# A change to a kernel

A Trainium2 kernel in raw Bass. Each change is traced through the code before it is run; then its result is given, and at the end why.

## The inputs

From the reference program:

~~~python
kernel_name = 'mk_seq_postln_d1_jaxref_r8_83b021'
~~~

The reference program's inputs, by name, type and shape:

~~~text
L0_attn_embeddings: float32 [8, 512, 128]
L0_attn_W_Q: float32 [128, 128]
L0_attn_W_K: float32 [128, 128]
L0_attn_W_V: float32 [128, 128]
L0_ffn_gate_w: float32 [128, 8]
L0_ffn_gate_b: float32 [8]
L0_ffn_w1: float32 [8, 128, 512]
L0_ffn_b1: float32 [8, 512]
L0_ffn_w2: float32 [8, 512, 128]
L0_ffn_b2: float32 [8, 128]
L0_ffn_ln_g: float32 [128]
L0_ffn_ln_b: float32 [128]
~~~

## The kernel

This version passes the check below. Parts that the changes do not touch are left out, as marked.

~~~python
from contextlib import ExitStack
import concourse.bass as bass
from concourse import mybir
F32 = mybir.dt.float32
F16 = mybir.dt.float16
BF16 = mybir.dt.bfloat16
I32 = mybir.dt.int32
U32 = mybir.dt.uint32
U8 = mybir.dt.uint8
ALU = mybir.AluOpType
ACT = mybir.ActivationFunctionType
AX = mybir.AxisListType
P = 128
GROUPS = (5, 3)
# ... lines 15 to 21 stand in the diff
MASKED = -1e30
RSQRT_MAGIC = float(0x5F3759DF)
def moe_block(nc, emb, W_Q, W_K, W_V, gate_w, gate_b, w1, b1, w2, b2, ln_g, ln_b, out):
    B, S, D = emb.shape
    E, _, F = w1.shape
    TB = S // P
    NT = B * TB
    N = NT * P
    FC = F // P
    TOPK = 2
    SCALE = float(D) ** -0.5
    G = len(GROUPS)
    assert D == P and TB == 4 and sum(GROUPS) == B and E == 8 and G == 2
    group_b0 = [sum(GROUPS[:g]) for g in range(G)]
    group_tiles = [nb * TB * TOPK + E - 1 for nb in GROUPS]
# ... lines 37 to 40 left out
    J = sum(group_tiles)
    MOST_TILES = max(group_tiles)
    BODIES = -(-J // UNROLL)
    LAST = J - (BODIES - 1) * UNROLL
    BOUND = group_first[1] // UNROLL
    BLOCKS = 2 * E - 1
    ROW = D + 2
    GATE, BACK = D, D + 1
# ... lines 49 to 51 left out
    with ctx:
        def sb(name, shape, dt=F32):
            return ctx.enter_context(nc.sbuf_tensor(name, shape, dt))
        def sem(name):
            return ctx.enter_context(nc.semaphore(name))
# ... lines 57 to 59 left out
        before = sb("before", [P, P], F16)
# ... lines 61 to 78 left out
        negmax = sb("negmax", [P, NT])
        rowsum = sb("rowsum", [P, NT])
# ... lines 81 to 87 left out
        rows = sb("rows", [P, TOPK, NT, ROW])
        gw = sb("gw", [P, E])
        gb = sb("gb", [P, E])
        lng = sb("lng", [P, D])
        lnb = sb("lnb", [P, D])
        logits = sb("logits", [P, TB, E])
        top = sb("top", [P, TB, E])
# ... lines 95 to 101 stand in the diff
        place = sb("place", [P, TB * E])
        picked_place = sb("picked_place", [P, TOPK, TB * E])
        slot_f = sb("slot_f", [P, TOPK * TB])
        slot_of = sb("slot_of", [P, B, TOPK * TB], U32)
        count = sb("count", [1, E])
# ... lines 107 to 111 left out
        skipped = sb("skipped", [1, MOST_TILES, E])
        passed_n = sb("passed_n", [1, MOST_TILES])
        skipped_n = sb("skipped_n", [1, MOST_TILES])
        pad_at = sb("pad_at", [1, G, E], I32)
# ... lines 116 to 121 stand in the diff
        b1_rows = sb("b1_rows", [E * FC, P])
        b1_cols = sb("b1_cols", [P, E * FC])
        bias_f = sb("bias_f", [LO + E, D])
# ... lines 125 to 131 stand in the diff
        h = sb("h", [P, RING, F])
        y = sb("y", [P, UNROLL, D])
        SETS = []
        for g, nb in enumerate(GROUPS):
            t0, m = group_b0[g] * TB, nb * TB // 2
            SETS += [(t0, t0 + m, g), (t0 + m, t0 + 2 * m, g)]
        pair = sb("pair", [P, TOPK, NT, D])
        sum_stats = sb("sum_stats", [P, NT, 6])
        sum_moments = sb("sum_moments", [P, NT, 2])
        sum_var, sum_tmp = sb("sum_var", [P, NT]), sb("sum_tmp", [P, NT])
        sum_rstd, sum_shift = sb("sum_rstd", [P, NT]), sb("sum_shift", [P, NT])
# ... lines 143 to 149 stand in the diff
        w_loaded = sem("w_loaded")
        gate_loaded, b1_loaded = sem("gate_loaded"), sem("b1_loaded")
        small_loaded = sem("small_loaded")
        x_loaded = [sem(f"x_loaded{b}") for b in range(B)]
        ew_loaded = sem("ew_loaded")
# ... lines 155 to 164 left out
        rstd_ready, rows_copied = sem("rstd_ready"), [sem(f"rows_copied{b}") for b in range(B)]
        logits_psum, logits_read = sem("logits_psum"), sem("logits_read")
        gap_ready, egap_ready = sem("gap_ready"), sem("egap_ready")
        both_ready = sem("both_ready")
        route_psum, route_read = sem("route_psum"), sem("route_read")
        dispatch_ready, numbers_ready = sem("dispatch_ready"), sem("numbers_ready")
        dispatched = [sem(f"dispatched{g}") for g in range(G)]
        padded_out = [sem(f"padded_out{g}") for g in range(G)]
        emptied = sem("emptied")
        bias_loaded, bias_ready = sem("bias_loaded"), sem("bias_ready")
# ... lines 175 to 181 stand in the diff
        y_returned = [sem(f"y_returned{s}") for s in range(UNROLL)]
        pair_loaded = [sem(f"pair_loaded{n}") for n in range(len(SETS))]
        added = [sem(f"added{n}") for n in range(len(SETS))]
        x1_ready = sem("x1_ready")
        moments_ready = [sem(f"moments_ready{n}") for n in range(len(SETS))]
# ... lines 187 to 193 stand in the diff
        def xn(t):
            return rows[:, 0, t, 0:D]
        def returns_of(g):
            end = group_first[g] + group_tiles[g]
            return [16 * len(range(s, end, UNROLL)) for s in range(UNROLL)]
        LOAD_AT = group_first[1] + 8
        ADD_AT = group_first[1] + 3
        FINAL_AT = group_first[1] + 8
        UNITS_A_TILE = 2
        EARLY_TILES, LATE_TILES = (SETS[n][1] - SETS[n][0] for n in (0, 2))
        LATE_ACT = LATE_TILES // 4 * 2
        NORM_AT = ((0, 0, FINAL_AT + 6), (1, 0, FINAL_AT + 11), (0, 1, FINAL_AT + 17))
        @block.sync
        def _(sp):
            emb_t = emb.rearrange("b (t p) d -> b p t d", p=P)
            def load_x(b):
                sp.dma_start(x[:, b * TB:(b + 1) * TB, :], emb_t[b]).then_inc(x_loaded[b], 16)
            def copy_rows(b):
                tiles = slice(b * TB, (b + 1) * TB)
                sp.wait_ge(xn_ready, b + 1)
                sp.dma_start(rows[:, 1, tiles, 0:D], rows[:, 0, tiles, 0:D]).then_inc(rows_copied[b], 16)
            def fill_pads(g, e, at):
                sp.dma_start(slots[bass.ds(at, P), :], empty[:, g * BLOCKS + e, :]).then_inc(padded_out[g], 16)
            def pad_rows(g):
                _, at = nc.values_load_multi_w_load_instructions(
                    pad_at[0:1, g, :], engines=[mybir.EngineType.SP], min_val=0, max_val=SLOTS - P,
                    skip_runtime_bounds_check_because="a region has room for a tile behind its last row")
                return at
            def tile_rows(first, n):
                _, at = nc.values_load_multi_w_load_instructions(
# ... lines 224 to 243 stand in the diff
            sp.dma_start(wv[:], W_V).then_inc(w_loaded, 16)
            load_x(1)
            sp.dma_start(b1_rows[:], b1.rearrange("e (c p) -> (e c) p", p=P)).then_inc(b1_loaded, 16)
            sp.dma_start(gw[:], gate_w).then_inc(gate_loaded, 16)
            sp.dma_start(gb[:], gate_b.rearrange("(a e) -> a e", a=1).broadcast_to([P, E])).then_inc(gate_loaded, 16)
            load_x(2)
            for r in (0, LO):
                sp.dma_start(bias_f[r:r + E, :], b2).then_inc(bias_loaded, 16)
            for b in range(3, B):
                load_x(b)
# ... lines 254 to 259 stand in the diff
            for g in range(G):
                first = region_0[g] + region[g] * E
                sp.dma_start(slots[first:first + (E - 1) * P, :].rearrange("(j p) w -> p j w", p=P),
                             empty[:, g * BLOCKS + E:(g + 1) * BLOCKS, :]).then_inc(emptied, 16)
            for b in range(group_b0[1]):
                copy_rows(b)
            copy_rows(group_b0[1])
# ... lines 267 to 274 stand in the diff
            sp.wait_ge(dispatched[0], 16 * TOPK * GROUPS[0] * TB)
            sp.wait_ge(padded_out[0], 16 * E)
            sp.wait_ge(emptied, 16 * G)
            for s, at in enumerate(tile_rows(0, UNROLL)):
                load_slots(s, at)
            copy_rows(rest[-1])
# ... lines 281 to 293 stand in the diff
                    load_slots(s, at[s])
                    if isinstance(i, int):
                        for n, (t0, t1, g) in enumerate(SETS):
                            if g == 0 and j == LOAD_AT + 2 * n:
                                if n == 0:
                                    for r, done in enumerate(returns_of(0)):
                                        sp.wait_ge(y_returned[r], done)
                                load_pair(n)
            with sp.Fori(1, BOUND - 1) as i:
                body(i)
            sp.wait_ge(numbers_ready, 2)
            for e, at in enumerate(pad_rows(1)):
                fill_pads(1, e, at)
            for i in range(BOUND - 1, BODIES):
                body(i)
            for r, done in enumerate(returns_of(1)):
                sp.wait_ge(y_returned[r], done)
# ... lines 311 to 314 left out
            for n, (t0, t1, _) in enumerate(SETS):
                sp.wait_ge(res_ready[n], (t1 - t0) // 2)
                sp.dma_start(out_p[:, t0:t1, :], pair[:, 1, t0:t1, :]).then_inc(stored, 16)
            sp.wait_ge(stored, 16 * len(SETS))
        @block.tensor
        def _(pe):
# ... lines 321 to 327 left out
            def project_g(b):
                pe.wait_ge(xT_ready, b + 1)
                nc.tensor.matmul(A0[:], mqk[:], xT[:], start=True, stop=True).then_inc(g_psum, 1)
# ... lines 331 to 370 left out
            def transpose_xn(b):
                pe.wait_ge(xn_ready, b + 1)
                if b:
                    pe.wait_ge(logits_read, b)
                    pe.wait_ge(route_read, b)
                else:
                    pe.wait_ge(b1_ready, 1)
                for t in range(TB):
                    m = nc.tensor.transpose(A1[:, t * P:(t + 1) * P], xn(b * TB + t), ident[:])
                m.then_inc(xnT_psum, 1)
            def gate(b):
                pe.wait_ge(xnT_ready, b + 1)
                if b == 0:
                    pe.wait_ge(gate_loaded, 32)
                for t in range(TB):
                    m = nc.tensor.matmul(A1[:, t * E:(t + 1) * E], xnT[:, t * P:(t + 1) * P], gw[:], start=True, stop=True)
                m.then_inc(logits_psum, 1)
            def prefix_sums(b):
                pe.wait_ge(both_ready, b + 1)
                where = prefix_psum
                nc.tensor.matmul(where, before[:], both[:, b % 2, :, :].rearrange("p t e -> p (t e)"), start=True, stop=False)
                for t in range(TB):
                    m = nc.tensor.matmul(where[:, (t + 1) * E:].rearrange("p (t e) -> p t e", e=E), ones_h[:],
                                         both[:, b % 2, t:t + 1, :].broadcast_to([P, TB - t, E]),
                                         start=False, stop=(t == TB - 1))
                m.then_inc(route_psum, 1)
            def step(b):
# ... lines 398 to 413 left out
                if b < B - 1:
                    scores(b + 1)
                if b:
                    gate(b - 1)
            pe.wait_ge(const_ready, FIRST_CONST)
            pe.wait_ge(w_loaded, 48)
            nc.tensor.transpose(A1[:, 0:P], wq[:], ident[:])
            nc.tensor.transpose(A1[:, P:2 * P], wk[:], ident[:]).then_inc(wT_psum, 1)
            transpose_x(0)
            pe.wait_ge(wT_ready, 1)
            nc.tensor.matmul(A1[:, 2 * P:3 * P], wqkT[:, 0:P], wqkT[:, P:2 * P], start=True, stop=True).then_inc(m_psum, 1)
            pe.wait_ge(m_ready, 1)
            project_g(0)
            project_v(0)
            scores(0)
            pe.wait_ge(b1_loaded, 16)
# ... lines 430 to 439 stand in the diff
            pe.wait_ge(v_ready, B)
            pe.wait_ge(pT_ready, B * UNITS)
            pe.wait_ge(attn_read, B)
            def transpose_slots(i, s):
                pe.wait_ge(slot_loaded[s], i * 16 + 16)
                if not isinstance(i, int) or i or s > 1:
                    pe.wait_ge(slotT_ready, i * UNROLL + (s - 1))
                nc.tensor.transpose(psT[s % 2][:, 0:P], slot_x[:, s, 0:D], ident[:]).then_inc(slotT_psum, 1)
            def one_hot(e):
# ... lines 449 to 458 stand in the diff
                if not isinstance(j, int) or j > 1:
                    pe.wait_ge(y_ready, j - 1)
                o = psY[s % 2][:, 0:D]
                nc.tensor.matmul(o, one_hot(e), bias[:], start=True, stop=False)
                for c in range(FC):
                    w2_c = w2_all[:].bitcast(U8)[:, 4 * c * D:][:, bass.ds(e[0], 4 * D)].bitcast(F32)
                    m = nc.tensor.matmul(o, h[:, s % RING, c * P:(c + 1) * P], w2_c, start=False, stop=(c == FC - 1))
                m.then_inc(y_psum, 1)
            def expert_numbers(first, n):
                _, e = nc.values_load_multi_w_load_instructions(expert_of[0:1, bass.ds(first, n)],
                                                                engines=[mybir.EngineType.PE], min_val=0, max_val=E - 1,
                                                                skip_runtime_bounds_check_because="table_link() computes 0 .. E - 1")
                return [(pe.snap(k * (4 * FC * D)), pe.snap(k * (2 * P))) for k in e]
            def body(i, first=False, last=False):
                tiles = LAST if last else UNROLL
                e = expert_numbers(i * UNROLL, tiles + LAG)
                for s in range(tiles):
                    if s + AHEAD < tiles:
# ... lines 477 to 488 stand in the diff
            body(0, first=True)
            with pe.Fori(1, BOUND) as i:
                body(i)
            pe.wait_ge(numbers_ready, 2)
            with pe.Fori(BOUND, BODIES - 1) as i:
                body(i)
            body(BODIES - 1, last=True)
            e = expert_numbers(J, LAG)
            for s in range(LAG):
                contract(J - LAG + s, (J - LAG + s) % UNROLL, e[s])
        @block.scalar
        def _(act):
            def copy_g(b):
                act.wait_ge(g_psum, b + 1)
                nc.scalar.activation(gT[:], A0[:], ACT.Copy).then_inc(g_ready, 1)
            def copy_v(b):
                act.wait_ge(v_psum, b + 1)
                nc.scalar.activation(v[:].rearrange("p t d -> p (t d)"), A0[:], ACT.Copy).then_inc(v_ready, 1)
            def copy_xnT(b):
                act.wait_ge(xnT_psum, b + 1)
                nc.scalar.activation(xnT[:], A1[:], ACT.Copy).then_inc(xnT_ready, 1)
            def copy_probsT(b, u):
                act.wait_ge(pT_psum, b * UNITS + (u + 1))
                a, n = OFF[UNIT[u][0]], OFF[UNIT[u][-1] + 1] - OFF[UNIT[u][0]]
                nc.scalar.activation(probsT[:, a:a + n], (T0, T1, T0)[u][:, 0:n], ACT.Copy).then_inc(pT_ready, 1)
            def normalise_x(b):
                act.wait_ge(rstd_ready, b + 1)
                for t in range(TB):
                    m = nc.scalar.activation(xn(b * TB + t), z[:, t, :], ACT.Identity, bias=shift[:, t:t + 1], scale=rstd[:, t:t + 1])
                m.then_inc(xn_ready, 1)
            def exponentials(b):
                for u in range(UNITS):
                    act.wait_ge(negmax_ready, b * UNITS + (u + 1))
                    for i in UNIT[u]:
                        col = slice(b * TB + i, b * TB + i + 1)
                        m = nc.scalar.activation(probs[:, OFF[i]:OFF[i + 1]], score[i], ACT.Exp,
                                                 bias=negmax[:, col], accum_out=rowsum[:, col])
                    m.then_inc(probs_ready, 1)
# ... lines 527 to 536 stand in the diff
                copy_probsT(b, 0)
                copy_probsT(b, 1)
# ... lines 539 to 545 stand in the diff
                if b < B - 1:
                    copy_v(b + 1)
                if b:
                    copy_xnT(b - 1)
                if b < B - 1:
                    exponentials(b + 1)
            act.wait_ge(ones_ready, 1)
            nc.scalar.activation(egap[:, 0:1], ones[:, 0:1], ACT.Exp)
            act.wait_ge(wT_psum, 1)
            nc.scalar.activation(wqkT[:], A1[:, 0:2 * P], ACT.Copy).then_inc(wT_ready, 1)
            act.wait_ge(m_psum, 1)
            nc.scalar.activation(mqk[:], A1[:, 2 * P:3 * P], ACT.Copy, scale=SCALE).then_inc(m_ready, 1)
            copy_xT(0)
            copy_g(0)
            copy_v(0)
# ... lines 561 to 579 stand in the diff
                t0 = SETS[n][0]
                act.wait_ge(moments_ready[n], second + 1)
                for t in range(t0 + first, t0 + end, 2):
                    for k in (t, t + 1):
# ... lines 584 to 603 stand in the diff
                body(i, last=(i == BODIES - 1))
            for n, second, at in NORM_AT:
                done = max(0, min(2 * (J - at), EARLY_TILES))
                if done < EARLY_TILES:
                    normalise(n, second, done, EARLY_TILES)
            normalise(1, 1, 0, EARLY_TILES)
            normalise(2, 0, 0, LATE_TILES)
            normalise(3, 0, 0, LATE_TILES)
            normalise(2, 1, 0, LATE_TILES)
            normalise(3, 1, 0, LATE_ACT)
        @block.vector
        def _(dve):
# ... lines 616 to 622 left out
            def residual(b):
                dve.wait_ge(attn_psum, b + 1)
                vec.reciprocal(rinv[:], rowsum[:, b * TB:(b + 1) * TB])
                dve.drain()
# ... lines 627 to 647 left out
            def norm_and_choose(b, norm=True, choose=True):
# ... lines 649 to 654 left out
                if choose:
                    dve.wait_ge(logits_psum, b)
                    vec.tensor_tensor(logits[:], A1[:, 0:TB * E].rearrange("p (t e) -> p t e", t=TB),
                                      gb[:].rearrange("p (a e) -> p a e", a=1).broadcast_to([P, TB, E]), ALU.add).then_inc(logits_read, 1)
                dve.drain()
# ... lines 660 to 665 left out
                dve.drain()
# ... lines 667 to 673 left out
                dve.drain()
# ... lines 675 to 681 left out
                if norm:
                    dve.drain()
                    rsqrt_step(1, rstd[:], var[:], square[:])
                if choose:
                    if not norm:
                        dve.drain()
                    vec.tensor_tensor(both[:, buf, 0:TB, :], chosen[:, buf, 0, :, :], chosen[:, buf, 1, :, :], ALU.add).then_inc(both_ready, 1)
                if norm:
                    for i in range(2, 8):
                        dve.drain()
                        rsqrt_step(i, rstd[:], var[:], square[:])
                    dve.drain()
                    vec.scalar_tensor_tensor(out=shift[:].rearrange("p (t a) -> p t a", a=1), in0=moments[:, :, 0:1], scalar=-1.0,
                                             in1=rstd[:].rearrange("p (t a) -> p t a", a=1), op0=ALU.mult, op1=ALU.mult).then_inc(rstd_ready, 1)
            ROUTE_LINKS = 4
            def route_link(b, q):
                g = 0 if b < group_b0[1] else 1
                tiles, buf = slice(b * TB, (b + 1) * TB), b % 2
                so_far = first_place[:, g, :] if b == group_b0[g] else running[:, buf, :]
                if q == 0:
                    dve.wait_ge(route_psum, b + 1)
                    vec.tensor_tensor(place[:].rearrange("p (t e) -> p t e", e=E),
                                      prefix_psum[:, 0:TB * E].rearrange("p (t e) -> p t e", e=E),
                                      so_far.rearrange("p (a e) -> p a e", a=1).broadcast_to([P, TB, E]), ALU.add)
                    vec.tensor_tensor(running[:, 1 - buf, :], prefix_psum[:, TB * E:], so_far, ALU.add).then_inc(route_read, 1)
# ... lines 707 to 720 stand in the diff
                done = running[0:1, (group_b0[g] + GROUPS[g]) % 2, :]
                by_tile = "p (a e) -> p a e"
                if q == 0:
                    vec.tensor_tensor(count[:], done, first_place[0:1, g, :], ALU.subtract)
                    vec.tensor_copy(pad_at[:, g, :], done)
                elif q == 1:
                    vec.tensor_scalar(padded_i[:], count[:], float(P - 1), None, ALU.add)
                elif q == 2:
                    vec.tensor_scalar(padded_i[:], padded_i[:], -P, None, ALU.bitwise_and)
                elif q == 3:
                    vec.tensor_copy(padded[:], padded_i[:])
                elif q == 4:
                    vec.tensor_tensor_scan(ends[:], ones[0:1, :], padded[:], 0.0, ALU.mult, ALU.add)
                    vec.tensor_scalar(skip[:], padded[:], -1.0, float(region[g]), ALU.mult, ALU.add)
                elif q == 5:
                    vec.tensor_tensor(passed[:, 0:nt, :],
                                      tile_start[:, 0:nt].rearrange("p (t a) -> p t a", a=1).broadcast_to([1, nt, E]),
                                      ends[:].rearrange(by_tile, a=1).broadcast_to([1, nt, E]), ALU.is_ge)
                elif q == 6:
                    vec.tensor_reduce(passed_n[:, 0:nt], passed[:, 0:nt, :], AX.X, ALU.add)
                    vec.tensor_tensor(skipped[:, 0:nt, :], passed[:, 0:nt, :],
                                      skip[:].rearrange(by_tile, a=1).broadcast_to([1, nt, E]), ALU.mult)
                else:
                    vec.tensor_scalar(expert_of[:, LAG + j0:LAG + j0 + nt], passed_n[:, 0:nt], float(E - 1), None, ALU.min)
                    vec.tensor_reduce(skipped_n[:, 0:nt], skipped[:, 0:nt, :], AX.X, ALU.add)
                    dve.drain()
                    vec.tensor_tensor(row_of[:, j0:j0 + nt], skipped_n[:, 0:nt], tile_row[:, g, 0:nt], ALU.add).then_inc(numbers_ready, 1)
            def step(b):
                if b > 1:
                    for q in range(ROUTE_LINKS):
                        route_link(b - 2, q)
                        dve.drain()
                    if b - 2 == group_b0[1] - 1:
                        for q in range(TABLE_LINKS):
                            table_link(0, q)
                            dve.drain()
# ... lines 757 to 760 left out
            def split_biases():
                dve.wait_ge(bias_loaded, 32)
                low = slice(LO, LO + E)
                vec.tensor_scalar(bias_f[low, :], bias_f[low, :], BSCALE, None, ALU.mult).then_inc(bias_ready, 1)
                vec.tensor_scalar(bias[0:E, :], bias_f[0:E, :], BSCALE, None, ALU.mult).then_inc(bias_ready, 1)
# ... lines 766 to 774 left out
            vec.tensor_copy(b1_cols[:], A1[:, 0:E * FC]).then_inc(b1_ready, 1)
            step(0)
            dve.wait_ge(gate_loaded, 32)
            dve.wait_ge(const_ready, NCONST)
            step(1)
# ... lines 780 to 790 stand in the diff
                vec.tensor_copy(slot_back[:, bass.ds(j, 1)], slot_x[:, s % UNROLL, BACK:ROW])
            def weigh(i, s):
                dve.wait_ge(y_psum, i * UNROLL + (s + 1))
                if not isinstance(i, int) or i:
                    dve.wait_ge(y_returned[s], i * 16)
                vec.tensor_scalar(y[:, s, :], psY[s % 2][:, 0:D], slot_x[:, s, GATE:GATE + 1], None, ALU.mult).then_inc(y_ready, 1)
            def set_stats(n, first, end):
                t0 = SETS[n][0]
                for t in range(t0 + first, t0 + end):
                    vec.bn_stats(sum_stats[:, t, :], pair[:, 0, t, :])
            def set_moments(n):
                t0, t1, _ = SETS[n]
                for t in range(t0, t1):
                    vec.bn_aggr(sum_moments[:, t, :], sum_stats[:, t, :])
            def set_rstd(n, third):
                t0, t1, _ = SETS[n]
                rstd_, var_, tmp_ = sum_rstd[:, t0:t1], sum_var[:, t0:t1], sum_tmp[:, t0:t1]
                one = "p (t a) -> p t a"
                if third == 0:
                    vec.tensor_scalar(var_.rearrange(one, a=1), sum_moments[:, t0:t1, 1:2], EPS, None, ALU.add)
                    dve.drain()
                for q in ((0, 1), (2, 3, 4), (5, 6, 7))[third]:
                    rsqrt_step(q, rstd_, var_, tmp_)
                    dve.drain()
                if third == 2:
                    vec.scalar_tensor_tensor(out=sum_shift[:, t0:t1].rearrange(one, a=1), in0=sum_moments[:, t0:t1, 0:1],
                                             scalar=-1.0, in1=sum_rstd[:, t0:t1].rearrange(one, a=1),
                                             op0=ALU.mult, op1=ALU.mult).then_inc(moments_ready[n], 1)
            def times_ln_g(n, first, end):
                t0 = SETS[n][0]
                z_ = pair[:, 1, t0 + first:t0 + end, :]
                vec.tensor_tensor(z_, z_, lng[:].rearrange("p (a d) -> p a d", a=1).broadcast_to([P, end - first, D]), ALU.mult)
            def plus_residual(n, first, end):
                t0 = SETS[n][0]
                tiles = slice(t0 + first, t0 + end)
                vec.tensor_tensor(pair[:, 0, tiles, :], pair[:, 1, tiles, :], rows[:, 0, tiles, 0:D], ALU.add)
            HEAD, REST = 9, 13
            EARLY_UNITS = 2 * (HEAD + REST)
            def early_unit(u):
                second = u >= 2 * HEAD
                n, q = divmod(u - 2 * HEAD, REST) if second else divmod(u, HEAD)
                half = EARLY_TILES // 2
                dve.drain()
                if second and q < 4:
                    first, end = ((0, half), (half, EARLY_TILES))[q % 2]
# ... lines 836 to 853 left out
            def moments_of(n):
                set_stats(n, 0, LATE_TILES)
                dve.drain()
                set_moments(n)
                dve.drain()
                for third in range(3):
                    set_rstd(n, third)
            def gain_and_residual(n):
                dve.wait_ge(normed[n], LATE_TILES // 2)
                times_ln_g(n, 0, LATE_TILES)
                dve.drain()
                plus_residual(n, 0, LATE_TILES)
                dve.drain()
            def late_sets():
                dve.drain()
                dve.wait_ge(pair_loaded[2], 16 * TOPK)
                t0, t1, _ = SETS[2]
                vec.tensor_tensor(pair[:, 0, t0:t1, :], pair[:, 0, t0:t1, :], pair[:, 1, t0:t1, :], ALU.add)
                dve.drain()
# ... lines 873 to 880 left out
                dve.drain()
                t0, t1, _ = SETS[3]
                for t in range(t0 + LATE_ACT, t1):
                    m = vec.tensor_scalar(pair[:, 1, t, :], pair[:, 0, t, :], sum_rstd[:, t:t + 1], sum_shift[:, t:t + 1],
                                          ALU.mult, ALU.add)
                m.then_inc(res_ready[3], (LATE_TILES - LATE_ACT) // 2)
            def body(i, first=False, last=False):
                for s in range(LAST if last else UNROLL):
                    if not last or s + AHEAD < LAST:
                        copy_slots(i * UNROLL + s + AHEAD, s + AHEAD)
                    if s >= LAG:
# ... lines 892 to 902 stand in the diff
                    if isinstance(i, int):
                        for k in range(UNITS_A_TILE):
                            u = (i * UNROLL + s - FINAL_AT) * UNITS_A_TILE + k
                            if 0 <= u < EARLY_UNITS:
# ... lines 907 to 912 stand in the diff
                body(i)
            for i in range(BOUND, BODIES):
                body(i, last=(i == BODIES - 1))
            for j in range(J - LAG, J):
                weigh(j // UNROLL, j % UNROLL)
# ... lines 918 to 921 left out
        def _(pool):
            made = sem("made")
            paused = sem("paused")
            g_ = nc.gpsimd
            g_.memset(ident[:], 0.0).then_inc(made, 1)
            g_.memset(mask[:], 0.0).then_inc(made, 1)
            pool.wait_ge(made, 2)
            g_.affine_select(out=ident[:], in_=ident[:], compare_op=ALU.not_equal, fill=1.0, base=0,
                             pattern=[[-1, P]], channel_multiplier=1).then_inc(const_ready, 1)
            g_.affine_select(out=mask[:], in_=mask[:], compare_op=ALU.is_ge, fill=MASKED, base=0,
                             pattern=[[-1, P]], channel_multiplier=1).then_inc(const_ready, 1)
            g_.memset(before[:], 1.0).then_inc(const_ready, 1)
            pool.wait_ge(const_ready, 3)
            g_.tensor_copy(ident_b[:], ident[:]).then_inc(const_ready, 1)
            g_.affine_select(out=before[:], in_=before[:], compare_op=ALU.is_gt, fill=0.0, base=0,
                             pattern=[[1, P]], channel_multiplier=-1).then_inc(const_ready, 1)
            g_.memset(ones_h[:], 1.0).then_inc(const_ready, 1)
            small = dict(channel_multiplier=0, allow_small_or_imprecise_dtypes=True)
            g_.iota(expert_id[:], [[1, E]], base=0, **small).then_inc(const_ready, 1)
            g_.iota(tile_start[:], [[P, MOST_TILES]], base=0, **small).then_inc(const_ready, 1)
            for k in range(G):
# ... lines 943 to 950 stand in the diff
            g_.memset(by_expert[:], 0.0).then_inc(made, 1)
            pool.wait_ge(made, 6)
            g_.iota(empty[:, :, BACK], [[P, G * BLOCKS]], base=TOPK * N, channel_multiplier=1,
                    allow_small_or_imprecise_dtypes=True).then_inc(const_ready, 1)
            hot = by_expert[:].rearrange("p (e m) -> p e m", e=E)
            g_.affine_select(out=hot, in_=hot, compare_op=ALU.not_equal, fill=1.0 / BSCALE, base=0,
                             pattern=[[-1, E], [0, P]], channel_multiplier=1).then_inc(made, 1)
            pool.wait_ge(made, 7)
            g_.affine_select(out=hot, in_=hot, compare_op=ALU.not_equal, fill=1.0 / BSCALE, base=-LO,
                             pattern=[[-1, E], [0, P]], channel_multiplier=1).then_inc(const_ready, 1)
            def dispatch(b, t):
                for k in range(TOPK):
                    g_.memset(pause_out[:], 0.0).then_inc(paused, 1)
                    pool.wait_ge(paused, (b * TB + t) * TOPK + k + 1)
                    c = k * TB + t
                    g_.indirect_dma_start(slots, bass.IndirectOffsetOnAxis(ap=slot_of[:, b, c:c + 1], axis=0),
                                          rows[:, k, b * TB + t, :], None).then_inc(dispatched[0 if b < group_b0[1] else 1], 16)
            def give_back(j):
                pool.wait_ge(y_ready, j + 1)
                g_.indirect_dma_start(returned, bass.IndirectOffsetOnAxis(ap=slot_back[:, j:j + 1], axis=0),
                                      y[:, j % UNROLL, :], None).then_inc(y_returned[j % UNROLL], 16)
            def add_ln_b(g):
                pool.wait_ge(dispatched[g], 16 * TOPK * GROUPS[g] * TB)
# ... lines 974 to 977 left out
            def add_pair(n):
                t0, t1, _ = SETS[n]
                pool.wait_ge(pair_loaded[n], 16 * TOPK)
                g_.tensor_tensor(pair[:, 0, t0:t1, :], pair[:, 0, t0:t1, :], pair[:, 1, t0:t1, :], ALU.add).then_inc(added[n], 1)
            for b in range(B - 2):
                pool.wait_ge(dispatch_ready, b + 1)
# ... lines 984 to 988 left out
            for b in range(B - 2, B):
                pool.wait_ge(dispatch_ready, b + 1)
# ... lines 991 to 1023 left out
~~~

## The check

Each version is built for the chip and then run in the instruction-level simulator with its race detector on. The run must end, and the outputs must be finite and agree with the reference within bounds. A version can fail by a data race, a semaphore race, a deadlock, NaN or inf, wrong values, a read of memory that it has not written, or a refusal by the build. The simulator fills memory that was never written with NaN and refuses most reads of bytes that still belong to an earlier tile.

## Change 1, to the kernel above

~~~diff
--- before.py
+++ after.py
@@ -15,7 +15,7 @@
 UNROLL = 8
 LAG = 3
 AHEAD = 2
-PAUSE = 480
+PAUSE = 200
 TEMPERATURE = 0.9
 EPS = 1e-5
 BSCALE = 64.0
@@ -95,7 +95,6 @@
         topi = sb("topi", [P, TB, E], U32)
         gap = sb("gap", [P, NT])
         egap = sb("egap", [P, NT])
-        p1 = sb("p1", [P, TB])
         chosen = sb("chosen", [P, 2, TOPK, TB, E], F16)
         both = sb("both", [P, 2, TB + 1, E], F16)
         running = sb("running", [P, 2, E])
@@ -116,6 +115,7 @@
         expert_of = sb("expert_of", [1, LAG + J + 2], I32)
         row_of = sb("row_of", [1, J], I32)
         empty = sb("empty", [P, G * BLOCKS, ROW])
+        w1_all = sb("w1_all", [P, E, F])
         w2_all = sb("w2_all", [P, E * FC * D])
         by_expert = sb("by_expert", [P, E * P], F16)
         LO = 32
@@ -125,7 +125,7 @@
         bias_t = sb("bias_t", [LO + E, D], F16)
         bias = sb("bias", [P, D], F16)
         RING = 4
-        w1_now = sb("w1_now", [P, UNROLL, F])
+        w1_now = sb("w1_now", [P, RING, F])
         slot_x = sb("slot_x", [P, UNROLL, ROW])
         slot_back = sb("slot_back", [P, J], U32)
         slot_xT = sb("slot_xT", [P, RING, P])
@@ -143,7 +143,7 @@
         bank = [ctx.enter_context(nc.psum_tensor(f"bank{i}", [P, 512], F32)) for i in range(8)]
         A0, A1, S01, S2, S3, T0, T1, O = bank
         score = [S01[:, 0:P], S01[:, P:3 * P], S2[:, 0:3 * P], S3[:, 0:4 * P]]
-        psT, psH, psY = (A0, O), (S01, S2, S3, A1), (T0, T1)
+        psT, psH, psY = (A0, O), (S01, S2, S3, S01, S2, S3, S01, S2), (T0, T1)
         prefix_psum = A1[:, P:P + (TB + 1) * E]
         const_ready = sem("const_ready")
         ones_ready = sem("ones_ready")
@@ -175,7 +175,7 @@
         b1_psum, b1_ready = sem("b1_psum"), sem("b1_ready")
         slot_loaded = [sem(f"slot_loaded{s}") for s in range(UNROLL)]
         wait_held = sem("wait_held")
-        w1_loaded = [sem(f"w1_loaded{s}") for s in range(UNROLL)]
+        w1_ready = sem("w1_ready")
         slotT_psum, slotT_ready = sem("slotT_psum"), sem("slotT_ready")
         h_psum, h_ready = sem("h_psum"), sem("h_ready")
         y_psum, y_ready = sem("y_psum"), sem("y_ready")
@@ -187,7 +187,7 @@
         normed = [sem(f"normed{n}") for n in range(len(SETS))]
         res_ready = [sem(f"res_ready{n}") for n in range(len(SETS))]
         stored = sem("stored")
-        NCONST, FIRST_CONST = 15, 4
+        NCONST, FIRST_CONST = 14 + len(SETS), 4
         UNITS = 3
         UNIT = [(0, 1), (2,), (3,)]
         block = ctx.enter_context(nc.Block())
@@ -224,20 +224,13 @@
                     row_of[0:1, bass.ds(first, n)], engines=[mybir.EngineType.SP], min_val=0, max_val=SLOTS - P,
                     skip_runtime_bounds_check_because="table_link() computes a tile's first row")
                 return at
-            def tile_experts(first, n):
-                _, e = nc.values_load_multi_w_load_instructions(
-                    expert_of[0:1, bass.ds(LAG + first, n)], engines=[mybir.EngineType.SP], min_val=0, max_val=E - 1,
-                    skip_runtime_bounds_check_because="table_link() computes 0 .. E - 1")
-                return e
-            def load_w1(s, e):
-                sp.dma_start(w1_now[:, s, :], w1[bass.ds(e, 1)].rearrange("a p f -> (a p) f")).then_inc(w1_loaded[s], 16)
             def load_slots(s, at):
                 sp.dma_start(slot_x[:, s, :], slots[bass.ds(at, P), :]).then_inc(slot_loaded[s], 16)
             def load_pair(n):
                 t0, t1, _ = SETS[n]
                 for k in range(TOPK):
                     sp.dma_start(pair[:, k, t0:t1, :],
-                                 returned[k * N + t0 * P:k * N + t1 * P, :].rearrange("(t p) d -> p t d", p=P)).then_inc(pair_loaded[n], 16)
+                                 returned[k * N + t0 * P:k * N + t1 * P, :].rearrange("(p t) d -> p t d", p=P)).then_inc(pair_loaded[n], 16)
             load_x(0)
             sp.dma_start(wq[:], W_Q).then_inc(w_loaded, 16)
             sp.dma_start(wk[:], W_K).then_inc(w_loaded, 16)
@@ -254,6 +247,7 @@
             for row, src in ((lng, ln_g), (lnb, ln_b)):
                 sp.dma_start(row[:], src.rearrange("(a e) -> a e", a=1).broadcast_to([P, D])).then_inc(small_loaded, 16)
             for e in range(E):
+                sp.dma_start(w1_all[:, e, :], w1[e]).then_inc(ew_loaded, 16)
                 sp.dma_start(w2_all[:, e * FC * D:(e + 1) * FC * D].rearrange("p (c d) -> p c d", c=FC),
                              w2[e].rearrange("(c p) d -> p c d", p=P)).then_inc(ew_loaded, 16)
             sp.wait_ge(const_ready, NCONST)
@@ -267,8 +261,6 @@
             sp.wait_ge(numbers_ready, 1)
             for e, at in enumerate(pad_rows(0)):
                 fill_pads(0, e, at)
-            for s, e in enumerate(tile_experts(0, UNROLL)):
-                load_w1(s, e)
             rest = list(range(group_b0[1] + 1, B))
             for b in rest[:-1]:
                 copy_rows(b)
@@ -281,13 +273,11 @@
             def body(i, pads=False):
                 if isinstance(i, int) and i == BOUND:
                     sp.wait_ge(numbers_ready, 2)
-                tiles = LAST if isinstance(i, int) and i == BODIES - 1 else UNROLL
-                at, e = tile_rows(i * UNROLL, tiles), tile_experts(i * UNROLL, tiles)
+                at = tile_rows(i * UNROLL, LAST if isinstance(i, int) and i == BODIES - 1 else UNROLL)
                 for s in range(len(at)):
                     j = i * UNROLL + s
                     sp.wait_ge(y_ready, j - (UNROLL - 1))
                     sp.sem_inc(wait_held, 1)
-                    load_w1(s, e[s])
                     if isinstance(i, int) and j == group_first[1]:
                         sp.wait_ge(dispatched[1], 16 * TOPK * GROUPS[1] * TB)
                         sp.wait_ge(padded_out[1], 16 * E)
@@ -430,10 +420,7 @@
             nc.tensor.transpose(A1[:, 0:E * FC], b1_rows[:], ident[0:E * FC, 0:E * FC]).then_inc(b1_psum, 1)
             for b in range(B):
                 step(b)
-            prefix_sums(B - 2)
-            transpose_xn(B - 1)
-            gate(B - 1)
-            pe.wait_ge(ew_loaded, 16 * E)
+            pe.wait_ge(ew_loaded, 16 * 2 * E)
             pe.wait_ge(const_ready, NCONST)
             pe.wait_ge(bias_ready, 5)
             pe.wait_ge(numbers_ready, 1)
@@ -449,10 +436,12 @@
                 return by_expert[:].bitcast(U8)[:, bass.ds(e[1], 2 * P)].bitcast(F16)
             def expand(i, s):
                 pe.wait_ge(slotT_ready, i * UNROLL + (s + 1))
-                pe.wait_ge(w1_loaded[s], i * 16 + 16)
+                pe.wait_ge(w1_ready, i * UNROLL + (s + 1))
+                if not isinstance(i, int) or i or s > 1:
+                    pe.wait_ge(h_ready, i * UNROLL + (s - 1))
                 for c in range(FC):
-                    o, cols = psH[s % RING][:, c * P:(c + 1) * P], slice(c * P, (c + 1) * P)
-                    m = nc.tensor.matmul(o, w1_now[:, s, cols], slot_xT[:, s % RING, :], start=True, stop=True)
+                    o, cols = psH[s][:, c * P:(c + 1) * P], slice(c * P, (c + 1) * P)
+                    m = nc.tensor.matmul(o, w1_now[:, s % RING, cols], slot_xT[:, s % RING, :], start=True, stop=True)
                 m.then_inc(h_psum, 1)
             def contract(j, s, e):
                 pe.wait_ge(h_ready, j + 1)
@@ -477,12 +466,16 @@
                         transpose_slots(i, s + AHEAD)
                     elif not last:
                         transpose_slots(i + 1, s + AHEAD - UNROLL)
-                    if first and s == LAG:
-                        pe.wait_ge(route_read, B)
                     if not first or s >= LAG:
                         contract(i * UNROLL + s - LAG, (s - LAG) % UNROLL, e[s])
                     expand(i, s)
+                    if first and s == 0:
+                        prefix_sums(B - 2)
                     if first and s == 1:
+                        transpose_xn(B - 1)
+                    if first and s == 2:
+                        gate(B - 1)
+                    if first and s == 4:
                         prefix_sums(B - 1)
             for s in range(AHEAD):
                 transpose_slots(0, s)
@@ -527,10 +520,10 @@
             def copy_xT(b):
                 act.wait_ge(xT_psum, b + 1)
                 nc.scalar.activation(xT[:], A0[:], ACT.Copy).then_inc(xT_ready, 1)
-            def gate_exp(b):
+            def gate_tanh(b):
                 tiles = slice(b * TB, (b + 1) * TB)
                 act.wait_ge(gap_ready, b + 1)
-                nc.scalar.activation(egap[:, tiles], gap[:, tiles], ACT.Exp, scale=1.0 / TEMPERATURE).then_inc(egap_ready, 1)
+                nc.scalar.activation(egap[:, tiles], gap[:, tiles], ACT.Tanh, scale=0.5 / TEMPERATURE).then_inc(egap_ready, 1)
             def step(b):
                 if b < B - 1:
                     copy_xT(b + 1)
@@ -539,7 +532,7 @@
                 if b < B - 1:
                     copy_g(b + 1)
                 if b > 1:
-                    gate_exp(b - 2)
+                    gate_tanh(b - 2)
                 copy_probsT(b, 2)
                 if b:
                     normalise_x(b - 1)
@@ -561,19 +554,19 @@
             exponentials(0)
             for b in range(B):
                 step(b)
-            normalise_x(B - 1)
-            copy_xnT(B - 1)
-            gate_exp(B - 2)
             def expert_numbers(first, n):
                 _, e = nc.values_load_multi_w_load_instructions(expert_of[0:1, bass.ds(first, n)],
                                                                 engines=[mybir.EngineType.Activation], min_val=0, max_val=E - 1,
                                                                 skip_runtime_bounds_check_because="table_link() computes 0 .. E - 1")
                 return e
+            def take_w1(s, e):
+                nc.scalar.activation(w1_now[:, s % RING, :], w1_all[:, bass.ds(e, 1), :].rearrange("p a f -> p (a f)"),
+                                     ACT.Copy).then_inc(w1_ready, 1)
             def gelu(j, s, first):
                 act.wait_ge(h_psum, j + 1)
                 for c in range(FC):
                     cols = slice(c * P, (c + 1) * P)
-                    m = nc.scalar.activation(h[:, s % RING, cols], psH[s % RING][:, cols], ACT.Gelu,
+                    m = nc.scalar.activation(h[:, s % RING, cols], psH[s][:, cols], ACT.Gelu,
                                              bias=b1_cols[:, c:][:, bass.ds(first, 1)])
                 m.then_inc(h_ready, 1)
             def normalise(n, second, first, end):
@@ -584,20 +577,32 @@
                         m = nc.scalar.activation(pair[:, 1, k, :], pair[:, 0, k, :], ACT.Identity,
                                                  bias=sum_shift[:, k:k + 1], scale=sum_rstd[:, k:k + 1])
                     m.then_inc(res_ready[n] if second else normed[n], 1)
-            def body(i, last=False):
+            def body(i, first=False, last=False):
                 tiles = LAST if last else UNROLL
-                e = expert_numbers(i * UNROLL + LAG, tiles)
+                n = tiles if last else tiles + AHEAD
+                e = expert_numbers(i * UNROLL + LAG, n)
                 for s in range(tiles):
+                    if s + AHEAD < n:
+                        take_w1(s + AHEAD, e[s + AHEAD])
                     gelu(i * UNROLL + s, s, act.snap(e[s] * FC))
+                    if first and s == 1:
+                        copy_xnT(B - 1)
+                    if first and s == 3:
+                        gate_tanh(B - 1)
                     if isinstance(i, int):
                         for n, second, at in NORM_AT:
                             if 0 <= 2 * (i * UNROLL + s - at) < EARLY_TILES:
                                 normalise(n, second, 2 * (i * UNROLL + s - at), 2 * (i * UNROLL + s - at) + 2)
+            act.wait_ge(ew_loaded, 16 * 2 * E)
             act.wait_ge(b1_ready, 1)
             act.wait_ge(numbers_ready, 1)
-            gate_exp(B - 1)
+            for s, e in enumerate(expert_numbers(LAG, AHEAD)):
+                take_w1(s, e)
+            normalise_x(B - 1)
+            gate_tanh(B - 2)
             nc.scalar.activation(unused[:], ones[:, 0:1], ACT.Gelu)
-            with act.Fori(0, BOUND - 1) as i:
+            body(0, first=True)
+            with act.Fori(1, BOUND - 1) as i:
                 body(i)
             act.wait_ge(numbers_ready, 2)
             for i in range(BOUND - 1, BODIES):
@@ -707,14 +712,13 @@
                 elif q == 1:
                     vec.tensor_tensor(picked_place[:], place[:].rearrange("p (a m) -> p a m", a=1).broadcast_to([P, TOPK, TB * E]),
                                       chosen[:, buf, :, :, :].rearrange("p k t e -> p k (t e)"), ALU.mult)
-                    dve.wait_ge(egap_ready, b + 1)
-                    vec.tensor_scalar(p1[:], egap[:, tiles], 1.0, None, ALU.add)
                 elif q == 2:
                     vec.tensor_reduce(slot_f[:], picked_place[:].rearrange("p k (t e) -> p (k t) e", e=E), AX.X, ALU.add)
-                    vec.reciprocal(rows[:, 0, tiles, GATE], p1[:])
+                    dve.wait_ge(egap_ready, b + 1)
+                    vec.tensor_scalar(rows[:, 0, tiles, GATE], egap[:, tiles], -0.5, 0.5, ALU.mult, ALU.add)
                 else:
                     vec.tensor_copy(slot_of[:, b, :], slot_f[:])
-                    vec.tensor_tensor(rows[:, 1, tiles, GATE], rows[:, 0, tiles, GATE], egap[:, tiles], ALU.mult).then_inc(dispatch_ready, 1)
+                    vec.tensor_scalar(rows[:, 1, tiles, GATE], egap[:, tiles], 0.5, 0.5, ALU.mult, ALU.add).then_inc(dispatch_ready, 1)
             TABLE_LINKS = 8
             def table_link(g, q):
                 nt, j0 = group_tiles[g], group_first[g]
@@ -780,11 +784,6 @@
             split_biases()
             for b in range(2, B):
                 step(b)
-            for q in range(ROUTE_LINKS):
-                dve.drain()
-                route_link(B - 2, q)
-            norm_and_choose(B, norm=False)
-            dve.drain()
             def copy_slots(j, s):
                 dve.wait_ge(slotT_psum, j + 1)
                 vec.tensor_copy(slot_xT[:, s % RING, :], psT[s % 2][:, 0:P]).then_inc(slotT_ready, 1)
@@ -892,11 +891,12 @@
                         weigh(i, s - LAG)
                     elif not first:
                         weigh(i - 1, s - LAG + UNROLL)
-                    if first:
-                        for q in (2 * s - 4, 2 * s - 3):
-                            if 0 <= q < ROUTE_LINKS:
-                                dve.drain()
-                                route_link(B - 1, q)
+                    if first and s == 2:
+                        norm_and_choose(B, norm=False)
+                    if first and s in (5, 6):
+                        for q in (2 * s - 10, 2 * s - 9):
+                            dve.drain()
+                            route_link(B - 1, q)
                     if isinstance(i, int) and i == 1:
                         dve.drain()
                         table_link(1, s)
@@ -907,6 +907,9 @@
                                 early_unit(u)
             for s in range(AHEAD):
                 copy_slots(s, s)
+            for q in range(ROUTE_LINKS):
+                dve.drain()
+                route_link(B - 2, q)
             body(0, first=True)
             body(1)
             with dve.Fori(2, BOUND) as i:
@@ -943,8 +946,9 @@
                 g_.iota(first_place[:, k, :], [[region[k], E]], base=region_0[k], **small).then_inc(const_ready if k else made, 1)
             for k in range(G):
                 g_.iota(tile_row[:, k, :], [[P, MOST_TILES]], base=region_0[k], **small).then_inc(const_ready if k else made, 1)
-            g_.iota(rows[:, :, :, BACK], [[N, TOPK], [P, NT]], base=0, channel_multiplier=1,
-                    allow_small_or_imprecise_dtypes=True).then_inc(const_ready, 1)
+            for t0, t1, _ in SETS:
+                g_.iota(rows[:, :, t0:t1, BACK], [[N, TOPK], [1, t1 - t0]], base=t0 * P, channel_multiplier=t1 - t0,
+                        allow_small_or_imprecise_dtypes=True).then_inc(const_ready, 1)
             g_.memset(expert_of[:], 0).then_inc(const_ready, 1)
             g_.memset(bias[:], 0.0).then_inc(const_ready, 1)
             g_.memset(empty[:], 0.0).then_inc(made, 1)
~~~

### Trace

1. The diff in order.
- `PAUSE` 480 to 200: Pool's `pause_out` delay.
- `p1` removed; `w1_all [P,E,F]` added; `w1_now` shrinks from 8 slots to 4.
- `psH` becomes eight entries over S01, S2, S3; A1 leaves it.
- `w1_loaded[s]` goes, `w1_ready` comes; `NCONST` becomes 14 + len(SETS).
- SP: per-tile w1 loads go, whole w1 goes into `w1_all` on `ew_loaded`; `load_pair` reads `(p t)`.
- PE: the last batch's routing matmuls move into `body(0)`; `expand` gets new waits; the `route_read, B` wait goes.
- ACT: Exp gate becomes Tanh; `take_w1` added; last-batch work moves.
- DVE: gate arithmetic, and routing of batches 6 and 7 moves.
- Pool: the BACK iota is split per set.

2. Sizes. GROUPS (5,3), B=8, NT=32: tiles 47 and 31, J=78, BODIES=10, LAST=6, BOUND=5. A `psH` bank holds F ≤ 512 fp32. With F=512, `w1_all` adds 16 KiB and `w1_now` gives back 8 KiB. The large printed buffers come to about 156 KiB (rows 32.5, pair 32, w1 and w2 32, empty 15.2, x perhaps 16, h and w1_now 16, y, slot_x and smaller ones). Several declarations are left out, so the total cannot be formed; the usable 208 KiB leaves ample room for the printed part.

3. NCONST. Counted in Pool: ident, mask, before (3), ident_b, before select, ones_h (6), expert_id, tile_start (8), `first_place` k=1, `tile_row` k=1 (10), rows iota, expert_of, bias, empty BACK, last by_expert select (15). Four iotas in place of one give 18 = 14 + 4. `made` is untouched.

4. Does the new BACK number match the new load? Iota: `base=t0*P`, `channel_multiplier=t1-t0`, so k*N + t0*128 + p*m + (t-t0). The load `(p t) d -> p t d` puts row t0*128 + p*m + (t-t0) at [p,t]. Sets are 10,10,6,6 tiles; the greatest offset is 127*10+9 = 1279 = 10*128-1. Equal, and without overlap between sets. SETS is defined before the block.

5. Gate values. Formerly p1 = 1/(1+exp(gap/T)) and p2 = p1*exp. Now tanh(gap/2T) gives 0.5 - 0.5*tanh = p1 and 0.5 + 0.5*tanh = p2. The `egap_ready` wait stands at q==2, before both readers. p1 has no remaining printed reader.

6. `w1_now` ring. ACT at tile j writes slot (j+2)%4, last used by tile j-2. Could PE still be reading? ACT has passed `act.wait_ge(h_psum, j+1)` for tile j-1, that is h_psum ≥ j, which covers `expand(j-2)`; the increment sits on its last matmul, and the Trainium skill's TensorE page says matmuls complete in program order. Tile 0 writes fresh slot 2. Tile 7 of a body writes s+2=9, slot 1, for tile i*8+9, which is slot 1 there too. Counts: two before the loop, eight per body, and in the last body n=6 gives four: 2+72+4 = 78 = J. PE waits `w1_ready` j+1, taken by ACT two tiles earlier.

7. Expert reads ahead. ACT's dynamic loop ends at i=3, reading tiles 24 to 33, all below 47, so `numbers_ready` 1 covers them. i=4 follows the wait for 2. i=8 reads indices 67 to 76 of 83.

8. `w1_all` and `w2_all` writes: 16 DMAs on `ew_loaded`, total 256, and both ACT and PE wait the full `16 * 2 * E`. Only the full sum is awaited, so partial DMA completions cannot satisfy it.

9. `psH` reuse. s=0..7 gives S01,S2,S3,S01,S2,S3,S01,S2; then tile 8 uses S01, last used by tile 6, distance 2, and tile 9 uses S2, last used by 7. `expand(j)` waits h_ready j-1, meaning gelu(j-2) is done. Tile 10 uses S3, distance 5. Tiles 0 and 1 have no such wait; the last scores are covered by PE's `pT_ready, B * UNITS`, since the probs transposes follow the score reads. No bank collision.

10. The A1 bank during `body(0)`. prefix_sums(6) follows expand(0): the earlier `transpose_xn(6)` waited route_read 6, and gate(6) waited xnT_ready; both_ready 7 follows the logits read. `transpose_xn(7)` waits logits_read 7 and route_read 7, so DVE has read prefix(6). copy_xnT(7) reads A1; gate(7) waits xnT_ready 8. norm_and_choose(8) waits logits_psum 8; prefix_sums(7) waits both_ready 8, after that read. A1 is not in `psH` now, so the removed `route_read, B` wait protects nothing.

11. Can `body(0)` lock? PE: transposes 0, 1, then 2 (slotT_ready 1), expand(0) (w1_ready 1), prefix(6). DVE: copy 0, copy 1, route_link(6,0) waits route_psum 7, which comes; q2 waits egap_ready 7, given by ACT's gate_tanh(6) before its body. PE s=1: transpose 3 needs slotT_ready 2, expand(1), transpose_xn(7) needs xn_ready 8, given by ACT before its body. ACT: gelu(0), take 3, gelu(1), copy_xnT(7). PE s=2: transpose 4 needs copy 2, done by DVE at s=0; expand(2) needs h_ready 1; gate(7). DVE s=2: copy 4, choose(8). ACT s=3: gelu(3), whose expand(3) needs h_ready 2, then gate_tanh(7) after DVE's gap. PE s=4: prefix(7). DVE s=5: links 0, 1; s=6: links 2, 3. Every wait is met by an earlier issue.

12. SP and Pool. SP's copy_rows(7) waits xn_ready 8, which depends on ACT's ew_loaded, numbers_ready and rstd, all issued before. dispatch_ready 8 now comes at DVE s=6; DVE needs `y_returned` only from `body(1)`. Pool's order after batch 6 is left out, but batches 0 to 4 go out first, which feed dispatched[0].

13. A middle trip: DVE at FA+9 may await normed[0], finished by ACT at tile FA+10. expand(FA+10) needs slotT_ready FA+11, from copy(FA+10) at DVE FA+8, and h_ready FA+9, from ACT itself. contract(FA+7) needs y_ready FA+6, from DVE FA+8. The tighter PE wait adds no cycle.

14. DVE hazards: each moved link has a drain before it; choose(8) writes chosen buffer 1 while link(6), already finished, used buffer 0. table_link(1) in `body(1)` drains after link(7).

15. Weighing: no fault followed through. The riskiest new access is ACT's overwrite of `w1_now[:, s % RING, :]`, closed by `act.wait_ge(h_psum, j + 1)` of the preceding gelu; next is the distance-2 reuse of S01, closed by the `h_ready` wait in `expand`. Remaining doubt lies in unseen Pool lines and the space total. The forecast is a pass.

Verdict before the run: it passes the check (chance of passing: 86 in 100).

### Result

The version deadlocked.

~~~text
DeadlockException: Deadlock detected!
simulate(): machine quiescent with 11 timeline(s) still parked — deadlock:
  Core 0: PE waits for ACT, ACT waits for PE.
  The program has branches, so an instruction said to be still to come may never run.
  Core 0: PE is stuck at I-1493 (EventSemaphore, just before kernel.py:444): w1_ready (Sem171) is 3 and must be >= 4. ACT I-3096 (Activation, kernel.py:563) would add 1, but comes 46 instructions after I-7298, where ACT is stuck; 13 more instructions would add to it.
  Core 0: ACT is stuck at I-7298 (FusedRegOps, just before kernel.py:569): h_psum (Sem174) is 3 and must be >= 4. PE I-1497 (Matmult, kernel.py:444) would add 1, but comes 4 instructions after I-1493, where PE is stuck; 26 more instructions would add to it.
  Core 0: SP is stuck at I-263 (EventSemaphore, just before kernel.py:228): y_ready (Sem177) is 1 and must be >= 2. DVE I-5597 (TensorScalarPtr, kernel.py:795) would add 1, but comes 2 instructions after I-5594, where DVE is stuck; 60 more instructions would add to it.
  Core 0
~~~

## Trying a fix

PE is at `expand` of tile 3 and needs `w1_ready` 4; ACT is at `gelu` of tile 3 and needs `h_psum` 4, which that `expand` must give. ACT should already have taken tile 5, yet `w1_ready` is 3. In ACT's `body`, the change sets `n = tiles if last else tiles + AHEAD`, 10 for body 0. Since `i` is an int, `for n, second, at in NORM_AT` rebinds `n` and leaves 0. So from s=1 on, `s + AHEAD < n` is false: two takes before the body plus one make 3. The message's 14 further takes agree: 8 in the loop body, one in each of six later int bodies. A repair must keep the count through all tiles. Renaming it does so in one place and leaves the older loop alone. The printed int branches of SP and DVE hold no such count.

~~~diff
--- before.py
+++ after.py
@@ -580,8 +580,8 @@
             def body(i, first=False, last=False):
                 tiles = LAST if last else UNROLL
-                n = tiles if last else tiles + AHEAD
-                e = expert_numbers(i * UNROLL + LAG, n)
+                known = tiles if last else tiles + AHEAD
+                e = expert_numbers(i * UNROLL + LAG, known)
                 for s in range(tiles):
-                    if s + AHEAD < n:
+                    if s + AHEAD < known:
                         take_w1(s + AHEAD, e[s + AHEAD])
                     gelu(i * UNROLL + s, s, act.snap(e[s] * FC))
~~~

With `known` untouched by the `NORM_AT` loop, ACT takes 2 + 9 * 8 + 4 = 78 tiles, each before the matching `expand` needs it, so this cycle is gone. The slot ring stays guarded by the preceding `h_psum` wait. The risk is what the early stop hid: the last batch's routing inside `body(0)`, the early sets' ordering and the left-out Pool lines. The printed waits for these close without a cycle, so a pass is likely. Chance of passing: 88 in 100.

The patched version passed the check.

The run confirms that the renamed count ends the deadlock and that the check passes, so nothing hidden behind it fails there; the patched version was not run on a chip. The patch cures the fault: the missing takes are issued, no wait is added, and change 1 is kept whole. Renaming the target of the `NORM_AT` loop, with its use in the `normalise` call, would serve as well.

## Why change 1 failed

The rule is Python's: a `for` target is an ordinary variable of its function, and it keeps its last value after the loop. Before change 1 the `NORM_AT` loop was harmless, because ACT's `body` had no other `n`. The missing semaphore increments are missing from the built program, so a chip would hang as well (not run); the Trainium skill's page on debugging hangs lists unsatisfiable semaphore waits as a cause.

The trace in hindsight. Step 6 went wrong. It counted "two before the loop, eight per body" and four in the last body, reading `if s + AHEAD < n` with `n` fixed at its first value. `for n, second, at in NORM_AT`, in the same function and the same `for s` loop, was not checked for what it rebinds, though it is printed as context just below the new lines. Running s=1 by hand would have shown it.

Step 11 relied on that count: its "take 3" is never issued. For `expand(3)` it listed only h_ready 2 and left out `pe.wait_ge(w1_ready, i * UNROLL + (s + 1))`. Its claim that every wait is met by an earlier issue is false there. Step 13 likewise leaves `w1_ready` out of what expand(FA+10) needs; what it says of the tighter `h_ready` wait is not contradicted. Step 15's "no fault followed through" and its forecast of a pass rest on these steps and are false; what it says of the `w1_now` overwrite and of S01 is not contradicted. Step 7's index ranges stand, because `expert_numbers` takes `n` before the loop rebinds it.

To carry over. When a change adds a local variable that is read again inside or after a Python loop, check every `for` target and assignment in that function for the same name. Where the variable decides which instructions are built, recount them, semaphore increments included, on the second trip.
